# A change to a kernel

A Trainium2 kernel in Tile for eight cores. Each change is traced through the code before it is run; then its result is given, and at the end why.

## The inputs

From the reference program:

~~~python
kernel_name = 'mk_hybrid_d1_jaxref_r8_85cd35'
~~~

The reference program's inputs, by name, type and shape, before any split over the cores:

~~~text
L0_attn_a_x: bfloat16 [2, 2048, 128]
L0_attn_a_Wqkv: bfloat16 [384, 128]
L0_attn_a_Wproj: bfloat16 [128, 128]
L0_attn_a_bproj: bfloat16 [128]
L0_attn_b_W_pe: bfloat16 [8, 62]
L0_attn_b_b_pe: bfloat16 [62]
L0_attn_b_stt_energy: bfloat16 [1, 16, 1, 31]
L0_attn_b_W_fc: bfloat16 [128, 128]
L0_attn_b_gamma: bfloat16 [128]
L0_attn_b_beta: bfloat16 [128]
L0_ffn_ln_gamma: bfloat16 [128]
L0_ffn_ln_beta: bfloat16 [128]
L0_ffn_router_w: bfloat16 [8, 128]
L0_ffn_w12: bfloat16 [8, 1024, 128]
L0_ffn_w3: bfloat16 [8, 128, 512]
~~~

## The kernel

This version passes the check below. Parts that the changes do not touch are left out, as marked.

~~~python
from contextlib import ExitStack, contextmanager
import concourse.bass as bass
from concourse import mybir
from concourse.libnrt import PhysicalAddress, get_dma_mask_from_physical
from concourse.masks import make_identity
from concourse.replica_groups import logical_to_physical_core_id
BF = mybir.dt.bfloat16
F32 = mybir.dt.float32
I32 = mybir.dt.int32
U32 = mybir.dt.uint32
AF = mybir.ActivationFunctionType
ALU = mybir.AluOpType
AX = mybir.AxisListType
ET = mybir.EngineType
ALL = [list(range(8))]
NT = 4
CAP = 1280.0
def input_shard_spec():
    return {
        "L0_attn_a_x": ("core_a", ("core_b", "hbm"), None),
        "L0_ffn_w12": (None, ("core_a", "core_b", "hbm"), None),
        "L0_ffn_w3": (None, ("core_a", "core_b", "hbm"), None),
    }
def kernel(tc, ins, outs):
    nc = tc.nc
    ins = {k: v[:] for k, v in ins.items()}
    V, S, G, T = nc.vector, nc.scalar, nc.gpsimd, nc.tensor
    def flat(ap):
        return ap.rearrange("p a b -> p (a b)")
    @contextmanager
    def after(*engines):
        with ExitStack() as st:
            for e in engines:
                prev = next((i for i in reversed(nc.cur_bb.bb.instructions) if i.engine == e), None)
                if prev is not None:
                    st.enter_context(tc.issue_after(prev))
            yield
    @contextmanager
    def ordered(*engines):
        bb = nc.cur_bb
        last = bb.bb.instructions[-1]
        yield
        assert nc.cur_bb is bb
        traced = bb.bb.instructions
        start = next(k for k in reversed(range(len(traced))) if traced[k] is last) + 1
        prev = {}
        for i in traced[start:]:
            if i.engine in engines:
                if i.engine in prev:
                    tc.add_manual_dep(i, prev[i.engine].name, mybir.DependencyInfo(mybir.DependencyClass.NoSync, mybir.DependencyReason.DATA), reason="ordered")
                prev[i.engine] = i
    def spin(n, ps):
        for _ in range(n):
            T.matmul(ps, ident[:], ident[:], start=True, stop=True, skip_group_check=True)
    def warm(n, bank):
        jk = banks[bank].tile([128, 1024], BF, name="jk", tag="bank")
        for _ in range(n):
            T.transpose(jk[:, 0:128], ident[:], ident[:])
    STRICT = (ET.PE, ET.DVE, ET.Activation)
    with (
        tc.sbuf_pool(name="const", bufs=1) as cp,
        tc.sbuf_pool(name="work", bufs=2) as wp,
        tc.sbuf_pool(name="one", bufs=1) as op,
        ExitStack() as psum,
    ):
        banks = [psum.enter_context(tc.psum_pool(name=f"bank{i}", bufs=1, reuse_waits="tile")) for i in range(8)]
        class Rot:
            def __init__(self, *idx):
                self.idx, self.k = idx, 0
            def tile(self, shape, dtype, name, tag=None):
                p = banks[self.idx[self.k % len(self.idx)]]
                self.k += 1
                return p.tile(shape, dtype, name=name, tag="bank")
        xb = cp.tile([128, NT, 128], BF, name="xb")
        nc.sync.dma_start(out=xb[:].rearrange("p (a b) c -> p a (b c)", b=2), in_=ins["L0_attn_a_x"].rearrange("o (a p b) c -> p (o a) (b c)", p=128, b=2))
        wq_raw = cp.tile([128, 3, 128], BF, name="wq_raw")
        nc.scalar.dma_start(out=wq_raw[:], in_=ins["L0_attn_a_Wqkv"].rearrange("(j e) c -> e j c", e=128))
        w12_raw = cp.tile([128, 8, 128], BF, name="w12_raw")
        nc.sync.dma_start(out=w12_raw[:], in_=ins["L0_ffn_w12"].rearrange("e f d -> f e d"))
        w3_raw = cp.tile([128, 512], BF, name="w3_raw")
        nc.scalar.dma_start(out=w3_raw[:], in_=ins["L0_ffn_w3"].rearrange("e d f -> (e d) f"))
        wp_raw = cp.tile([128, 128], BF, name="wp_raw")
        nc.sync.dma_start(out=wp_raw[:], in_=ins["L0_attn_a_Wproj"])
        bproj_row = cp.tile([1, 128], BF, name="bproj_row")
        nc.sync.dma_start(out=bproj_row[:], in_=ins["L0_attn_a_bproj"].unsqueeze(0))
        ident = cp.tile([128, 128], BF, name="ident")
        make_identity(nc, ident[:])
        eps = cp.tile([128, 3], F32, name="eps")
        for i, v in enumerate((1e-5, 1e-10, 1e-6)):
            V.memset(eps[:, i : i + 1], v)
        nident = cp.tile([128, 128], BF, name="nident")
        ones = cp.tile([128, 128], BF, name="ones")
        V.memset(ones[:], 1.0)
        maskh = cp.tile([128, 16], BF, name="maskh")
        G.memset(maskh[:], 1.0)
        G.affine_select(out=maskh[:], in_=maskh[:], pattern=[[-8, 16]], compare_op=ALU.is_ge, fill=0.0, base=0, channel_multiplier=1)
        G.affine_select(out=maskh[:], in_=maskh[:], pattern=[[8, 16]], compare_op=ALU.is_ge, fill=0.0, base=7, channel_multiplier=-1)
        mask8 = cp.tile([128, 16, 8], BF, name="mask8")
        G.tensor_copy(mask8[:], maskh[:].unsqueeze(2).broadcast_to([128, 16, 8]))
        pid = G.partition_id()
        i8 = cp.tile([128, 8], I32, name="i8")
        G.iota(i8[:], pattern=[[1, 8]], base=0, channel_multiplier=0)
        r8 = cp.tile([128, 8], F32, name="r8")
        G.tensor_copy(r8[:], i8[:])
        i84 = cp.tile([128, 2, 4], I32, name="i84")
        G.iota(i84[:], pattern=[[0, 2], [1, 4]], base=0, channel_multiplier=0)
        q8 = cp.tile([128, 8], F32, name="q8")
        G.tensor_copy(q8[:], flat(i84[:]))
        pidf = cp.tile([128, 1], F32, name="pidf")
        G.tensor_copy(pidf[:], r8[:, bass.ds(pid, 1)])
        qf = cp.tile([128, 1], F32, name="qf")
        G.tensor_copy(qf[:], q8[:, bass.ds(pid, 1)])
        b4f = cp.tile([128, 1], F32, name="b4f")
        G.tensor_tensor(b4f[:], pidf[:], qf[:], ALU.subtract)
        b4e = cp.tile([128, 1], F32, name="b4e")
        G.tensor_scalar(b4e[:], b4f[:], 4.0, None, ALU.add)
        ge4 = cp.tile([128, 8], F32, name="ge4")
        G.tensor_scalar(ge4[:], r8[:], b4f[:], None, ALU.is_ge)
        sel_bt = cp.tile([128, 8], F32, name="sel_bt")
        G.tensor_scalar(sel_bt[:], r8[:], b4e[:], None, ALU.is_lt)
        G.tensor_tensor(sel_bt[:], sel_bt[:], ge4[:], ALU.mult)
        def stat_tiles(nm):
            return (
                op.tile([128, NT, 6], F32, name=nm + "st"),
                op.tile([128, NT, 2], F32, name=nm + "mv"),
                op.tile([128, NT], F32, name=nm + "rs"),
            )
        def stat(s, xt, n):
            V.bn_stats(s[0][:, n, :], xt[:, n, :])
            V.bn_aggr(s[1][:, n, :], s[0][:, n, :])
        def rstd(s, mul, which, a=0, b=NT):
            S.activation(s[2][:, a:b], s[1][:, a:b, 1], AF.Abs_reciprocal_sqrt, bias=eps[:, which : which + 1], scale=mul)
        def preload(func, after):
            d = wp.tile([128, 1], F32, name="dummy")
            S.activation(d[:], after, func)
        def norm(out, xt, s, n, eng=None):
            (eng or V).tensor_scalar(out, xt, s[1][:, n, 0:1], s[2][:, n : n + 1], ALU.subtract, ALU.mult)
        def late_consts(c):
            tri2 = c["tri2"] = cp.tile([128, 2, 256], BF, name="tri2")
            for b in range(2):
                G.affine_select(out=tri2[:, b, :].rearrange("p (u v) -> p u v", u=2), in_=ones[:].unsqueeze(1).broadcast_to([128, 2, 128]), pattern=[[128, 2], [1, 128]], compare_op=ALU.is_ge, fill=0.0, base=-b, channel_multiplier=-2)
            pm1f = cp.tile([128, 1], F32, name="pm1f")
            G.tensor_scalar(pm1f[:], pidf[:], -1.0, None, ALU.add)
            selp = c["selp"] = cp.tile([128, 2, 8], F32, name="selp")
# ... lines 145 to 148 left out
            base_s = cp.tile([128, 1], F32, name="base_s")
            G.tensor_scalar(base_s[:], qf[:], 512.0, None, ALU.mult)
            iu = cp.tile([128, 5], I32, name="iu")
            G.iota(iu[:], pattern=[[128, 5]], base=-29, channel_multiplier=1)
            cntf = cp.tile([128, 5], F32, name="cntf")
            G.tensor_scalar(cntf[:], iu[:], base_s[:], None, ALU.add)
            posm = cp.tile([128, 1], F32, name="posm")
# ... lines 156 to 158 left out
            c["invc"] = cp.tile([128, 640], F32, name="invc")
            wblk = c["wblk"] = cp.tile([128, 62, 16], BF, name="wblk")
            G.tensor_tensor(wblk[:], wpe_rep[:].unsqueeze(2).broadcast_to([128, 62, 16]), maskh[:].unsqueeze(1).broadcast_to([128, 62, 16]), ALU.mult)
            bpeh = cp.tile([1, 62], BF, name="bpeh")
            G.tensor_copy(bpeh[:, 31:62], bpe_row[:, 31:62])
            G.tensor_scalar(bpeh[:, 0:31], bpe_row[:, 0:31], 0.5, None, ALU.mult)
            c["brow"] = cp.tile([128, 62, 16], BF, name="brow")
            c["bpeh"] = bpeh
            c["sttk"] = cp.tile([128, 31, 16], BF, name="sttk")
            CW = c["CW"] = cp.tile([128, 16, 8, 2, 9], BF, name="CW")
            cwo = c["cwo"] = cp.tile([128, 128], BF, name="cwo")
            G.memset(cwo[:], 1.0)
            band = c["band"] = cp.tile([128, 192], BF, name="band")
            G.memset(band[:], 0.0)
            G.affine_select(out=band[:], in_=band[:], pattern=[[1, 192]], compare_op=ALU.not_equal, fill=1.0, base=-62, channel_multiplier=-1)
            c["oall"] = op.tile([128, 8, 2, 256], BF, name="oall")
            c["cid"] = cp.tile([128, 544, 2], BF, name="cid")
            G.memset(c["cid"][:, 542:544, :], 0.0)
        def late_pieces(c):
            rcn = cp.tile([128, 5], F32, name="rcn")
            dg = c["dg"] = cp.tile([128, 5, 128], F32, name="dg")
            def counts():
                V.reciprocal(rcn[:], c["cntf"][:])
                V.tensor_tensor(rcn[:, 0:1], rcn[:, 0:1], c["posm"][:], ALU.mult)
            def diag(*js):
                def f():
                    for j in js:
                        G.tensor_scalar(dg[:, j, :], identf[:], rcn[:, j : j + 1], None, ALU.mult)
                return f
            def one(i):
                return lambda: G.tensor_scalar(c["CW"][:, :, :, i, 8:9].rearrange("p a b c -> p (a b) c"), c["cwo"][:].unsqueeze(2), par[:, i : i + 1], None, ALU.mult)
            def brow():
                G.tensor_scalar(nident[:], ident[:], -1.0, None, ALU.mult)
                G.memset(c["brow"][:], 0.0)
                G.tensor_copy(c["brow"][0:1], c["bpeh"][:].unsqueeze(2).broadcast_to([1, 62, 16]))
            def sttk():
                G.tensor_copy(c["sttk"][:], stt_hk[:].rearrange("p h k -> p k h"))
            return {11: brow, 12: sttk, 13: counts, 15: diag(0), 17: diag(1), 18: diag(2), 20: diag(3), 22: diag(4), 26: one(0), 28: one(1)}
        rep8 = cp.tile([8, 16, 8], BF, name="rep8")
        G.tensor_copy(rep8[:], ident[0:8, 0:8].unsqueeze(1).broadcast_to([8, 16, 8]))
        wf_raw = cp.tile([128, 128], BF, name="wf_raw")
        rt_raw = cp.tile([8, 128], BF, name="rt_raw")
        lngb_b = cp.tile([128, 2], BF, name="lngb_b")
        wpe8 = cp.tile([8, 62], BF, name="wpe8")
        bpe_row = cp.tile([1, 62], BF, name="bpe_row")
        stt_hk = cp.tile([128, 16, 31], BF, name="stt_hk")
        gb_bc = cp.tile([128, 2, 128], BF, name="gb_bc")
        with after(ET.SP):
            nc.sync.dma_start(out=rt_raw[:], in_=ins["L0_ffn_router_w"])
            nc.sync.dma_start(out=wpe8[:], in_=ins["L0_attn_b_W_pe"])
            nc.sync.dma_start(out=wf_raw[:], in_=ins["L0_attn_b_W_fc"])
            nc.sync.dma_start(out=lngb_b[:, 0:1], in_=ins["L0_ffn_ln_gamma"].unsqueeze(1))
            nc.sync.dma_start(out=lngb_b[:, 1:2], in_=ins["L0_ffn_ln_beta"].unsqueeze(1))
            nc.sync.dma_start(out=bpe_row[:], in_=ins["L0_attn_b_b_pe"].unsqueeze(0))
            nc.sync.dma_start(out=flat(stt_hk[:]), in_=ins["L0_attn_b_stt_energy"].rearrange("a h b k -> (a b) (h k)").broadcast_to([128, 496]))
            nc.sync.dma_start(out=gb_bc[:, 0, :], in_=ins["L0_attn_b_gamma"].unsqueeze(0).broadcast_to([128, 128]))
            nc.sync.dma_start(out=gb_bc[:, 1, :], in_=ins["L0_attn_b_beta"].unsqueeze(0).broadcast_to([128, 128]))
        W12 = cp.tile([128, 8, 8, 128], BF, name="W12")
        W3 = cp.tile([128, 8, 4, 128], BF, name="W3")
        kve = op.tile([128, 8, 9], F32, name="kve")
        x1 = op.tile([128, NT, 128], F32, name="x1")
        s1 = stat_tiles("m1")
        C = {}
        identf = cp.tile([128, 128], F32, name="identf")
        lngb = cp.tile([128, 2], F32, name="lngb")
        ebase = cp.tile([128, 4], F32, name="ebase")
        onesf = cp.tile([128, 128], F32, name="onesf")
        tri_s = cp.tile([128, 128], BF, name="tri_s")
        tri = cp.tile([128, 128], BF, name="tri")
        sel_lt = cp.tile([128, 8], F32, name="sel_lt")
        wpe_rep = cp.tile([128, 62], BF, name="wpe_rep")
        wfcT = cp.tile([128, 128], BF, name="wfcT")
        rtT = cp.tile([128, 8], BF, name="rtT")
        par = cp.tile([128, 2], F32, name="par")
        alt = cp.tile([1, 2, 128], BF, name="alt")
        def pool_consts():
            make_identity(nc, identf[:])
            G.tensor_copy(lngb[:], lngb_b[:])
            G.memset(onesf[:], 1.0)
            G.memset(ebase[:], 2.718281828459045)
            G.affine_select(out=tri[:], in_=ones[:], pattern=[[1, 128]], compare_op=ALU.is_ge, fill=0.0, base=0, channel_multiplier=-1)
            G.affine_select(out=tri_s[:], in_=ones[:], pattern=[[1, 128]], compare_op=ALU.is_ge, fill=0.0, base=-1, channel_multiplier=-1)
            G.tensor_scalar(sel_lt[:], r8[:], pidf[:], None, ALU.is_lt)
        pp0, pp1, pj0, pj1, pt_ = Rot(0, 1), Rot(3, 4), Rot(2), Rot(5), Rot(6, 7)
        if True:
            wqT = cp.tile([128, 3, 128], BF, name="wqT")
            xn = op.tile([128, NT, 128], BF, name="xn")
            xnT = op.tile([128, 512], BF, name="xnT")
            phik = op.tile([128, NT, 128], BF, name="phik")
            vx = op.tile([128, NT, 129], BF, name="vx")
            phiq = op.tile([128, 512], BF, name="phiq")
            w12m = cp.tile([128, 8, 128], BF, name="w12m")
            w3m = cp.tile([128, 4, 128], BF, name="w3m")
            wprojT = cp.tile([128, 128], BF, name="wprojT")
            kvm = op.tile([128, 16, 8], F32, name="kvm")
            kvs = op.tile([128, 9], F32, name="kvs")
            sa = stat_tiles("a")
            def phi_act(ps):
                e = wp.tile([128, 512], BF, name="phie", bufs=3)[:, 0 : ps.shape[1]]
                S.activation(e, ps, AF.Exp)
                return e
            def phi_dve(out, ps, e):
                V.tensor_scalar(e, e, 1.0, None, ALU.min)
                V.scalar_tensor_tensor(out, ps, 0.0, e, ALU.max, ALU.add)
            with ordered(*STRICT):
                preload(AF.Abs_reciprocal_sqrt, eps[:, 0:1])
                pt = pt_.tile([128, 1024], BF, name="pt", tag="t")
                for j in range(3):
                    T.transpose(pt[:, 128 * j : 128 * j + 128], wq_raw[:, j, :], ident[:])
                S.copy(flat(wqT[:]), pt[:, 0:384])
                V.memset(vx[:, :, 128:129], 1.0)
                for n in range(NT):
# ... lines 271 to 273 left out
                rstd(sa, 1.0, 0)
                preload(AF.Exp, sa[2][:, 0:1])
                ptx = [pt_.tile([128, 1024], BF, name=f"ptx{i}", tag="t") for i in range(2)]
                for n in range(NT):
                    norm(xn[:, n, :], xb[:, n, :], sa, n)
                    T.transpose(ptx[n // 2][:, 128 * (n % 2) : 128 * (n % 2) + 128], xn[:, n, :], ident[:])
                V.tensor_copy(xnT[:, 0:256], ptx[0][:, 0:256])
                S.copy(xnT[:, 256:512], ptx[1][:, 0:256])
                kps = [p_.tile([128, 2, 128], F32, name=f"kps{i}", tag="p") for i, p_ in enumerate((pp0, pp1))]
                for n in range(NT):
                    T.matmul(kps[n // 2][:, n % 2, :], xnT[:, 128 * n : 128 * n + 128], wqT[:, 1, :], start=True, stop=True)
                vps = pp0.tile([128, 512], F32, name="vps", tag="p")
                for n in range(NT):
                    T.matmul(vps[:, 128 * n : 128 * n + 128], xnT[:, 128 * n : 128 * n + 128], wqT[:, 2, :], start=True, stop=True)
                ek = [phi_act(flat(kps[i][:])) for i in range(2)]
                S.copy(vx[:, :, 0:128], vps[:].rearrange("p (n c) -> p n c", n=NT))
                for i in range(2):
                    phi_dve(phik[:, 2 * i : 2 * i + 2, :].rearrange("p n c -> p (n c)"), flat(kps[i][:]), ek[i])
                pt12 = pt_.tile([128, 1024], BF, name="pt12", tag="t")
                for e in range(8):
                    T.transpose(pt12[:, 128 * e : 128 * e + 128], w12_raw[:, e, :], ident[:])
                S.copy(flat(w12m[:]), pt12[:])
                qps = pp1.tile([128, 512], F32, name="qps", tag="p")
                T.matmul(qps[:], wqT[:, 0, :], xnT[:], start=True, stop=True)
                kvps = pp0.tile([128, 129], F32, name="kvps", tag="p")
# ... lines 299 to 305 left out
                pt3 = pt_.tile([128, 1024], BF, name="pt3", tag="t")
                for c in range(4):
                    T.transpose(pt3[:, 128 * c : 128 * c + 128], w3_raw[:, 128 * c : 128 * c + 128], ident[:])
                T.transpose(pt3[:, 512:640], wp_raw[:], ident[:])
                S.copy(flat(w3m[:]), pt3[:, 0:512])
                S.copy(wprojT[:], pt3[:, 512:640])
                preload(AF.Abs_reciprocal_sqrt, eps[:, 0:1])
                prj = [p_.tile([128, 2, 128], F32, name=f"prj{i}", tag="prj") for i, p_ in enumerate((pj0, pj1))]
                for n in range(NT):
                    T.matmul(prj[n // 2][:, n % 2, :], ident[:], xb[:, n, :], start=(n % 2 == 0), stop=False, skip_group_check=True)
                for n in range(NT):
                    T.matmul(prj[n // 2][:, n % 2, :], ones[0:1, :], bproj_row[:], start=False, stop=False, skip_group_check=True)
                ptw = pt_.tile([128, 1024], BF, name="ptw", tag="t")
                T.transpose(ptw[:, 0:128], wf_raw[:], ident[:])
                T.transpose(ptw[:, 128:136], rt_raw[:], ident[0:8, 0:8])
                V.memset(alt[:], 0.0)
                V.memset(alt[:, 0, 0:128:2], 1.0)
                V.memset(alt[:, 1, 1:128:2], 1.0)
                wrp = pp1.tile([128, 64], F32, name="wrp", tag="p")
# ... lines 325 to 334 left out
                def send12(i):
                    cc.remote_dma_broadcast_einops(W12[:, :, 2 * i : 2 * i + 2, :], w12m[:, 2 * i : 2 * i + 2, :], remote_sem=s[i], repeat="R p e f -> S p R e f")
# ... lines 337 to 348 left out
            with ordered(*STRICT):
                kvt = op.tile([128, 8, 9], F32, name="kvt")
                V.tensor_tensor(kvt[:], kve[:], sel_bt[:].unsqueeze(2).broadcast_to([128, 8, 9]), ALU.mult)
                kvsum = op.tile([128, 9], F32, name="kvsum")
                V.tensor_reduce(kvsum[:], kvt[:].rearrange("p r f -> p f r"), AX.X, ALU.add)
                KS = op.tile([128, 128], BF, name="KS")
                V.tensor_scalar(KS[:], flat(mask8[:]), kvsum[:, 8:9], None, ALU.mult)
                warm(14, 6)
                KV = op.tile([128, 16, 8], BF, name="KV")
                V.tensor_tensor(KV[:], kvsum[:, 0:8].unsqueeze(1).broadcast_to([128, 16, 8]), mask8[:], ALU.mult)
                attT = op.tile([128, 512], BF, name="attT")
                dn, oo = [], []
                for i in range(2):
                    d_ = (pp0, pp1)[i].tile([128, 256], F32, name=f"dn{i}", tag="p")
                    T.matmul(d_[:], KS[:], phiq[:, 256 * i : 256 * i + 256], start=True, stop=True)
                    dn.append(d_)
                for i in range(2):
                    o_ = (pp0, pp1)[i].tile([128, 256], F32, name=f"oo{i}", tag="p")
# ... lines 367 to 369 left out
                for i in range(2):
                    cs_ = slice(256 * i, 256 * i + 256)
                    dq = wp.tile([128, 256], F32, name="dq")
# ... lines 373 to 386 left out
                xh1 = op.tile([128, NT, 128], F32, name="xh")
                def x1_copy(i):
                    S.copy(x1[:, 2 * i : 2 * i + 2, :], prj[i][:])
                for n in range(NT):
                    norm(xh1[:, n, :], prj[n // 2][:, n % 2, :], s1, n)
        def moe(xh, nm, xin, done, hook=None, first=None, act_half=1, split=False, ahead=2):
# ... lines 393 to 395 left out
            N = len(items)
# ... lines 397 to 401 left out
            with ordered(*STRICT):
                ptf = [pm.tile([128, 256], F32, name=f"ptf{i}", tag="m") for i in range(2)]
                xT = op.tile([128, 512], BF, name="xT")
                xTb = op.tile([128, 512], F32, name="xTb")
                xlo = op.tile([128, 512], BF, name="xlo")
# ... lines 407 to 410 left out
                def early_mm(ks, half=slice(0, 256)):
                    for k in ks:
                        early[k] = (pg.tile([128, 512], F32, name="g", tag="g"), pu.tile([128, 512], F32, name="u", tag="u"))
                        if not act_half and k == 0:
                            spin(7, early[k][0][:, 256:384])
                        for j in range(2):
                            T.matmul(early[k][j][:, half], W12[:, 4 * j + k, 0, :], xT[:, half], start=True, stop=True)
# ... lines 418 to 435 left out
                gate = op.tile([128, NT, 8], F32, name="gate")
                acc = op.tile([128, NT, 128], F32, name=nm + "acc")
                def ffn1(k):
# ... lines 439 to 444 left out
                    g = (g0 or pg.tile([128, 512], F32, name="g", tag="g"))[:, 0:w]
                    T.matmul(g[:, v], W12[:, c, e, :], xT[:, t], start=True, stop=True)
                    sg = wp.tile([128, 512], BF, name="sg", bufs=4)[:, 0:w]
                    S.activation(sg, g, AF.Silu)
                    u = (u0 or pu.tile([128, 512], F32, name="u", tag="u"))[:, 0:w]
                    T.matmul(u[:, v], W12[:, 4 + c, e, :], xT[:, t], start=True, stop=True)
                    if k == 31 and not split:
                        ub = wp.tile([128, 256], BF, name="ub")
                        S.copy(ub[:], u[:, 256:512])
                        u = u, ub
                    if k in (1, 3, 5, 7):
                        ub = wp.tile([128, 512], BF, name="ub")
# ... lines 457 to 459 left out
                def hmul(k):
                    sg, u = hs[k]
                    h = wp.tile([128, 512], BF, name="h", bufs=9)[:, 0 : sg.shape[1]]
                    if k == 31 and not split:
                        V.tensor_tensor(h[:, 0:256], sg[:, 0:256], u[0][:, 0:256], ALU.mult)
                        h1 = wp.tile([128, 256], BF, name="h1", bufs=1)
                        G.tensor_tensor(h1[:], sg[:, 256:512], u[1][:], ALU.mult)
                        hs[k] = h, h1
                        return
                    V.tensor_tensor(h, sg, u, ALU.mult)
                    hs[k] = h
                def ffn2(k):
                    e, c, a = items[k]
                    if a == 1 and c == 0:
                        ys[e] = pu.tile([128, NT, 128], F32, name="yl", tag="u")
                    elif e not in ys:
                        ys[e] = pm.tile([128, NT, 128], F32, name="y", tag="m")
# ... lines 477 to 485 left out
                def evacuate(e, i):
                    y = ys[e]
                    if i == 0 or e not in yws:
                        yws[e] = wp.tile([128, NT, 128], F32, name="yw", bufs=3)
                    for n in (2 * i, 2 * i + 1):
                        S.activation(yws[e][:, n, :], y[:, n, :], AF.Copy, scale=gate[:, n, e : e + 1])
                    if e >= 5:
                        half = slice(2 * i, 2 * i + 2)
                        G.tensor_tensor(acc[:, half, :], yws[e][:, half, :], acc[:, half, :], ALU.add)
                    elif i == 1:
                        G.tensor_tensor(acc[:], yws[e][:], (xin if e == 0 else acc)[:], ALU.add)
                lg = pm.tile([128, NT, 8], F32, name="lg", tag="m")
                cps = pm.tile([128, NT + 1, 8], F32, name="cps", tag="m")
                lgs = op.tile([128, NT, 8], F32, name="lgs")
                srt = op.tile([128, NT, 8], F32, name="srt")
                sri = op.tile([128, NT, 8], U32, name="sri")
                idx = op.tile([128, NT, 2], F32, name="idx")
                oh = op.tile([128, 2, NT, 8], F32, name="oh")
                mask = op.tile([128, NT, 8], BF, name="mask")
                posl = op.tile([128, NT + 1, 8], F32, name="posl")
                cev = op.tile([128, 8, 8], F32, name=nm + "cev")
                d2 = op.tile([128, NT], F32, name="d2")
                sm = op.tile([128, NT], F32, name="sm")
                p12 = op.tile([128, 2, NT], F32, name="p12")
                gw = op.tile([128, 2, NT, 8], F32, name="gw")
                cm = op.tile([128, 8, 8], F32, name="cm")
                pre = op.tile([128, 8], F32, name="pre")
                kept = op.tile([128, NT, 8], F32, name="kept")
                def r_low(i):
                    if True:
                        V.scalar_tensor_tensor(xlo[:, 256 * i : 256 * i + 256], ptf[i][:], lngb[:, 0:1], xTb[:, 256 * i : 256 * i + 256], ALU.mult, ALU.subtract)
                def r_logits(i):
                    for n in (2 * i, 2 * i + 1):
                        T.matmul(lg[:, n, :], xT[:, 128 * n : 128 * n + 128], rtT[:], start=True, stop=False)
                        T.matmul(lg[:, n, :], xlo[:, 128 * n : 128 * n + 128], rtT[:], start=False, stop=True)
                def r_max():
                    V.tensor_scalar(lgs[:], lg[:], -1e4, 1e4, ALU.max, ALU.min)
                    for n in range(NT):
                        V.max(srt[:, n, :], lgs[:, n, :])
                def r_index():
                    for n in range(NT):
                        V.max_index(sri[:, n, :], srt[:, n, :], lgs[:, n, :])
                    G.tensor_copy(idx[:], sri[:, :, 0:2])
                def r_onehot():
                    V.tensor_tensor(
                        oh[:].rearrange("p k n e -> p n k e"),
                        r8[:].unsqueeze(1).unsqueeze(1).broadcast_to([128, NT, 2, 8]),
                        idx[:].unsqueeze(3).broadcast_to([128, NT, 2, 8]),
                        ALU.is_equal,
                    )
                    G.tensor_tensor(mask[:], oh[:, 0], oh[:, 1], ALU.add)
# ... lines 537 to 549 left out
                def r_exchange():
                    V.tensor_copy(posl[:], cps[:])
                    with tc.collective(replica_groups=ALL, shared_outs=[cev[:]], sems=1) as cc:
                        (rsem,) = cc.sems
                        cc.remote_dma_broadcast_einops(cev[:], posl[:, NT, :], remote_sem=rsem, repeat="R p f -> S p R f")
                        cc.wait_inc(rsem, 16, acquire=[cev[:]])
                def r_gate():
                    V.reciprocal(p12[:, 0], sm[:])
                    G.tensor_tensor(p12[:, 1], d2[:], p12[:, 0], ALU.mult)
                    G.tensor_tensor(gw[:], oh[:], p12[:].unsqueeze(3).broadcast_to([128, 2, NT, 8]), ALU.mult)
                    G.tensor_tensor(gate[:], gw[:, 0], gw[:, 1], ALU.add)
                def r_prefix():
                    G.tensor_tensor(cm[:], cev[:], sel_lt[:].unsqueeze(2).broadcast_to([128, 8, 8]), ALU.mult)
                    V.tensor_reduce(pre[:], cm[:].rearrange("p r e -> p e r"), AX.X, ALU.add)
                    V.tensor_scalar(pre[:], pre[:], -1.0, CAP - 0.5, ALU.mult, ALU.add)
                def r_kept():
                    V.tensor_tensor(kept[:], posl[:, 0:NT, :], pre[:].unsqueeze(1).broadcast_to([128, NT, 8]), ALU.is_lt)
                    G.tensor_tensor(gate[:], gate[:], kept[:], ALU.mult)
                steps = {1: [lambda: r_low(0)], 2: [lambda: r_logits(0), lambda: r_low(1)], 3: [lambda: r_logits(1), r_max], 4: [r_index], 5: [r_onehot], 6: [r_count], 7: [r_exchange], 8: [r_gate], 9: [r_prefix], 10: [r_kept]}
                todo, k2, freed = [], 0, {-2: 0, -1: 0}
                for j in range(N + 4):
# ... lines 571 to 577 left out
                    if j >= 11:
# ... lines 579 to 593 left out
                        if split and j == N:
                            for n in (2, 3):
                                V.scalar_tensor_tensor(acc[:, n, :], ys[6][:, n, :], gate[:, n, 6:7], acc[:, n, :], ALU.mult, ALU.add)
                        for _ in range(2 if j < 13 else 1):
                            if todo:
                                e, i = todo.pop(0)
# ... lines 600 to 602 left out
                    n2 = 0
                    lag = (3 if k < 28 else 1) if split else (3 if k < 28 else 4)
                    while k2 < min(N, j) and at[k2] <= k - lag and (items[k2][0] in ys or freed.get(items[k2][0] - 2, 99) <= k) and (n2 < 2 or k > 29):
                        ffn2(k2)
                        k2 += 1
# ... lines 608 to 612 left out
                def last(a):
                    for b in range(2):
                        T.matmul(ys[7][:, 2 * a + b, :], hs[31][a][:, 128 * b : 128 * b + 128], W3[:, :, 3, 112:128], start=False, stop=True, skip_group_check=True)
                if not split:
                    done(ys[7], acc, gate, last)
                else:
                    for e, a in finished:
                        assert e == 7
                        done(a, ys[7], acc, gate)
        x2 = op.tile([128, NT, 128], F32, name="x2")
        sb = stat_tiles("b")
        def done1(y, acc, gate, last):
            last(0)
            last(1)
            preload(AF.Abs_reciprocal_sqrt, eps[:, 0:1])
            def add(n):
                V.scalar_tensor_tensor(x2[:, n, :], y[:, n, :], gate[:, n, 7:8], acc[:, n, :], ALU.mult, ALU.add)
            def bn(n):
                V.bn_stats(sb[0][:, n, :], x2[:, n, :])
            def ag(n):
                V.bn_aggr(sb[1][:, n, :], sb[0][:, n, :])
            for f, n in ((add, 0), (add, 1), (bn, 0), (add, 2), (bn, 1), (ag, 0), (add, 3), (ag, 1), (bn, 2), (bn, 3), (ag, 2), (ag, 3)):
                f(n)
                if f is ag and n % 2:
                    rstd(sb, 1.0, 0, n - 1, n + 1)
        moe(xh1, "m1", x1, done1, late_pieces(C), x1_copy)
        x3 = op.tile([128, NT, 128], F32, name="x3")
        s2 = stat_tiles("m2")
        tri2, selp, invc, wblk, brow, sttk, _, CW, band, cid = (C[k] for k in ("tri2", "selp", "invc", "wblk", "brow", "sttk", "par", "CW", "band", "cid"))
        xh2 = op.tile([128, NT, 128], F32, name="xh2")
        dg = C["dg"]
        pg, pu, pt_, pm = Rot(0, 1), Rot(2, 3), Rot(4, 5), Rot(6, 7)
        with ordered(*STRICT):
            ipss = []
            for h_ in range(2):
                ips = pt_.tile([128, 512], F32, name="ips", tag="m")
                w_ = 512 if h_ == 0 else 128
                T.matmul(ips[:, 0:w_], onesf[:], dg[:].rearrange("p a b -> p (a b)")[:, 512 * h_ : 512 * h_ + w_], start=True, stop=True)
                ipss.append(ips)
            for h_ in range(2):
                w_ = 512 if h_ == 0 else 128
                S.copy(invc[:, 512 * h_ : 512 * h_ + w_], ipss[h_][:, 0:w_])
            preload(AF.Tanh, sb[2][:, 2:3])
            warm(8, 0)
            ybh = op.tile([128, NT, 128], BF, name="ybh")
            ybl = op.tile([128, NT, 128], BF, name="ybl")
            yb = op.tile([128, NT, 128], F32, name="yb")
            x2b = op.tile([128, NT, 128], F32, name="x2b")
            cs = pm.tile([128, 512], F32, name="cs", tag="m")
            for n in range(NT):
# ... lines 663 to 667 left out
                T.matmul(cs[:, 256 * a : 256 * a + 256], ybh[:, n, :], tri2[:, b, :], start=(n == 0), stop=(b == 1))
            warm(8, 1)
            tail = op.tile([128, 30], F32, name="tail")
            V.tensor_copy(tail[:], cs[:, 482:512])
            te = op.tile([128, 8, 30], F32, name="te")
# ... lines 673 to 679 left out
            def g_mm(n):
                gp = pg.tile([128, 496], F32, name="gp", tag="g")
                T.matmul(gp[:], ones[:], brow[:, 31:62, :].rearrange("p k h -> p (k h)"), start=True, stop=False)
                gps.append(gp)
            def d_mm(n):
                dps = pu.tile([128, 496], F32, name="dps", tag="u")
                T.matmul(dps[:], ones[:], brow[:, 0:31, :].rearrange("p k h -> p (k h)"), start=True, stop=False)
                dpss.append(dps)
            def bias_mm(n):
                g_mm(n)
                d_mm(n)
            eps_ = {}
            def e_stt(n):
                eps_[n] = banks[(7, 6, 4, 5)[n]].tile([128, 31, 16], F32, name="ep", tag="bank")
                T.matmul(eps_[n][:], ident[:], sttk[:], start=True, stop=False, skip_group_check=True)
            bias_mm(0)
            bias_mm(1)
            e_stt(0)
            warm(10, 5)
            jp = op.tile([128, 2, 8], F32, name="jp")
            pre2 = op.tile([128, 2], F32, name="pre2")
            ciT = op.tile([128, 512], BF, name="ciT")
            cih = op.tile([128, 30], BF, name="cih")
# ... lines 703 to 710 left out
            def windows_pe(hb):
                pw = banks[7 - hb].tile([128, 8, 128], BF, name="pw", tag="bank")
                for b in range(8):
                    w0 = 64 * (8 * hb + b)
                    T.transpose(pw[:, b, :], cidf[:, w0 : w0 + 128], ident[:])
                return pw
            def windows_act(hb, pw, i, eng):
                pwv = pw[:].rearrange("p b (i q d) -> p b i q d", i=2, q=8)[:, :, i]
                dst = CW[:, 8 * hb : 8 * hb + 8, :, i, 0:8]
                if eng is S:
                    S.activation(dst, pwv, AF.Copy, scale=par[:, i : i + 1])
                else:
                    eng.tensor_scalar(dst, pwv, par[:, i : i + 1], None, ALU.mult)
            cv = op.tile([128, NT, 128], BF, name="cv")
            cvT = op.tile([128, 512], BF, name="cvT")
            vg = op.tile([128, NT, 128], F32, name="vg")
            sc = stat_tiles("c")
            Bts = []
            def gate_mm(n):
                T.matmul(gps[n][:], ciT[:, 128 * n : 128 * n + 128], wblk[:, 31:62, :].rearrange("p k h -> p (k h)"), start=False, stop=True)
            def dyn_mm(n):
                T.matmul(dpss[n][:], ciT[:, 128 * n : 128 * n + 128], wblk[:, 0:31, :].rearrange("p k h -> p (k h)"), start=False, stop=True)
            def e_tanh(n):
                ths[n] = wp.tile([128, 496], BF, name="th")
                S.activation(ths[n][:], gps[n][:], AF.Tanh, scale=0.5)
            def e_mul(n):
                ens[n] = wp.tile([128, 31, 16], BF, name="en", bufs=4)
                V.scalar_tensor_tensor(ens[n][:].rearrange("p k h -> p (k h)"), ths[n][:], 1.0, dpss[n][:], ALU.add, ALU.mult)
            def e_add(n):
                T.matmul(eps_[n][:], ident[:], ens[n][:], start=False, stop=True, skip_group_check=True)
            mxs = {}
            def e_max(n):
                mxs[n] = wp.tile([128, 16], BF, name="mx", bufs=4)
                V.tensor_reduce(mxs[n][:], eps_[n][:].rearrange("p k h -> p h k"), AX.X, ALU.max)
            def e_sub(n):
                T.matmul(eps_[n][:], nident[:], mxs[n][:].unsqueeze(1).broadcast_to([128, 31, 16]), start=False, stop=True, skip_group_check=True)
            def e_exp(n):
                we = wes[n] = wp.tile([128, 31, 16], BF, name="we", bufs=4)
                S.activation(we[:].rearrange("p k h -> p (k h)"), eps_[n][:].rearrange("p k h -> p (k h)"), AF.Exp)
            wes, wps, wTs, ats = {}, {}, {}, {}
            def w_trans(n):
                wps[n] = banks[3 * (n % 2)].tile([128, 8, 128], BF, name="wps", tag="bank")
                wev = wes[n][:].rearrange("p k (i q) -> p q (k i)", q=8)
                for q in range(8):
                    T.transpose(wps[n][0:62, q, :], wev[:, q, :], ident[:])
            def w_copy(n, q, eng):
                if n not in wTs:
                    wTs[n] = wp.tile([64, 8, 128], BF, name="wT")
                half = slice(4 * q, 4 * q + 4)
                (eng.copy if eng is S else eng.tensor_copy)(wTs[n][0:62, half, :], wps[n][0:62, half, :])
            shs = {}
            def w_shift(n, hf):
                wv = wTs[n][:].rearrange("p q (b s) -> p q b s", s=32)
                ps = shs[n, hf] = banks[1 + hf].tile([128, 16, 8, 4], F32, name="sh", tag="bank")
                for k in range(16):
                    t = 16 * hf + k
                    T.matmul(ps[:, k], band[0:62, 62 - 2 * t : 190 - 2 * t], wv[0:62, :, :, t], start=True, stop=True, skip_group_check=True)
            def w_at(n, hf, eng):
                if n not in ats:
                    ats[n] = wp.tile([128, 8, 4, 32], BF, name="at")
                dst = ats[n][:, :, :, 16 * hf : 16 * hf + 16]
                for i in range(2):
                    qs = slice(4 * i, 4 * i + 4)
                (eng.copy if eng is S else eng.tensor_copy)(dst, shs[n, hf][:].rearrange("p s q b -> p q b s"))
            gate_mm(0)
            dyn_mm(0)
            G.tensor_copy(cid[:, 30:542, :], ciT[:].unsqueeze(2).broadcast_to([128, 512, 2]))
            G.tensor_copy(cid[:, 0:30, :], cih[:].unsqueeze(2).broadcast_to([128, 30, 2]))
            e_tanh(0)
            gate_mm(1)
# ... lines 781 to 802 left out
            e_sub(1)
            dyn_mm(3)
            e_exp(1)
            e_mul(2)
            e_add(2)
            w_trans(0)
            w_copy(0, 0, S)
            w_copy(0, 1, S)
            e_mul(3)
            e_max(2)
            e_add(3)
            w_trans(1)
            e_sub(2)
            e_exp(2)
            pw0 = windows_pe(0)
            e_max(3)
            e_sub(3)
            e_exp(3)
            for i in range(2):
                windows_act(0, pw0, i, V)
            w_shift(0, 0)
            w_shift(0, 1)
            w_at(0, 0, V)
            w_copy(1, 0, S)
            w_copy(1, 1, V)
            w_at(0, 1, S)
            w_trans(2)
            pw1 = windows_pe(1)
            for n in range(1, NT):
                norm(yb[:, n, :], x2[:, n, :], sb, n, G)
            G.tensor_tensor(ybl[:], yb[:], ybh[:], ALU.subtract)
            G.tensor_tensor(x2b[:], x2[:], gb_bc[:, 1:2, :].broadcast_to([128, NT, 128]), ALU.add)
            fcs, pos, ptcs = {}, {}, {}
            def c_res(a):
                fc = banks[6 + a // 2].tile([128, 2, 128], F32, name="fc", tag="bank")
                for n in (a, a + 1):
                    T.matmul(fc[:, n - a, :], ident[:], ybh[:, n, :], start=(n == a), stop=False, skip_group_check=True)
                    T.matmul(fc[:, n - a, :], ident[:], ybl[:, n, :], start=False, stop=False, skip_group_check=True)
                    fcs[n] = fc[:, n - a, :]
            def c_conv(n, w=0):
                at = ats[n]
                bank = banks[4].tile([128, 512], F32, name="po", tag="bank")
                pos[n] = po = bank[:, 0:144].rearrange("p (q i m) -> p q i m", q=8, i=2)
                spin(w, bank[:, 256:384])
                for q in range(8):
                    for b in range(4):
                        T.matmul(po[32 * b : 32 * b + 32, q].rearrange("p i m -> p (i m)"), at[:, q, b, :], CW[:, 4 * n + b, q].rearrange("p i m -> p (i m)"), start=True, stop=True, tile_position=(0, 32 * b))
            def c_norm(n):
                po = pos[n]
                rc = wp.tile([128, 8, 2], F32, name="rc")
                V.reciprocal(rc[:], po[:, :, :, 8])
                V.tensor_tensor(cv[:, n, :].rearrange("p (i q d) -> p q i d", i=2, q=8), po[:, :, :, 0:8], rc[:].unsqueeze(3).broadcast_to([128, 8, 2, 8]), ALU.mult)
            def c_ft(n, w=0):
                ptcs[n] = banks[5].tile([128, 1024], BF, name="ptc", tag="bank")
                for _ in range(w):
                    T.transpose(ptcs[n][:, 512:640], ident[:], ident[:])
                T.transpose(ptcs[n][:, 0:128], cv[:, n, :], ident[:])
                S.copy(cvT[:, 128 * n : 128 * n + 128], ptcs[n][:, 0:128])
            def c_fm(n):
                a, b = divmod(n, 2)
                T.matmul(fcs[n], cvT[:, 256 * a + b : 256 * a + 256 : 2], wfcT[:], start=False, stop=True, skip_group_check=True)
            def c_stat(a):
                for n in (a, a + 1):
                    V.bn_stats(sc[0][:, n, :], fcs[n])
                for n in (a, a + 1):
                    V.bn_aggr(sc[1][:, n, :], sc[0][:, n, :])
            def c_rs(a):
                rstd(sc, 1.0, 2, a, a + 2)
            def c_vg(*ns):
                for n in ns:
                    V.scalar_tensor_tensor(vg[:, n, :], fcs[n], sc[1][:, n, 0:1], gb_bc[:, 0, :], ALU.subtract, ALU.mult)
            def c_x3(a):
                for n in (a, a + 1):
                    V.scalar_tensor_tensor(x3[:, n, :], vg[:, n, :], sc[2][:, n : n + 1], x2b[:, n, :], ALU.mult, ALU.add)
            def c_x3s(a):
                for n in (a, a + 1):
                    V.bn_stats(s2[0][:, n, :], x3[:, n, :])
                for n in (a, a + 1):
                    V.bn_aggr(s2[1][:, n, :], s2[0][:, n, :])
                rstd(s2, 1.0 + 1e-5, 1, a, a + 2)
            nb = op.tile([128, 2], F32, name="nb")
            def c_xh_act():
                V.scalar_tensor_tensor(nb[:], s2[1][:, 0:2, 0], -1.0, s2[2][:, 0:2], ALU.mult, ALU.mult)
                for n in range(2):
                    S.activation(xh2[:, n, :], x3[:, n, :], AF.Identity, bias=nb[:, n : n + 1], scale=s2[2][:, n : n + 1])
            def c_xh(a):
                for n in (a, a + 1):
                    norm(xh2[:, n, :], x3[:, n, :], s2, n)
            warm(18, 1)
            c_conv(0)
            w_shift(1, 0)
            w_shift(1, 1)
            for i in range(2):
                windows_act(1, pw1, i, V)
            w_copy(2, 0, S)
            w_at(1, 0, S)
            c_norm(0)
            w_copy(2, 1, V)
            w_at(1, 1, V)
            w_trans(3)
            c_ft(0)
            c_conv(1)
            c_norm(1)
            w_shift(2, 0)
            w_shift(2, 1)
            w_copy(3, 0, S)
            w_copy(3, 1, V)
            w_at(2, 0, S)
            w_at(2, 1, V)
            c_res(0)
            c_ft(1)
            preload(AF.Abs_reciprocal_sqrt, eps[:, 0:1])
            c_conv(2)
            c_norm(2)
            w_shift(3, 0)
            w_shift(3, 1)
            c_fm(0)
            c_fm(1)
            w_at(3, 0, S)
            w_at(3, 1, V)
            c_stat(0)
            c_rs(0)
            c_res(2)
            c_ft(2, 3)
            c_vg(0)
            c_conv(3)
            c_norm(3)
            c_vg(1)
            c_ft(3, 3)
            c_fm(2)
            c_fm(3)
            warm(26, 5)
            c_x3(0)
            c_x3s(0)
            c_stat(2)
            c_rs(2)
            c_xh_act()
            c_vg(2, 3)
            c_x3(2)
            c_x3s(2)
            preload(AF.Silu, s2[2][:, 2:3])
            c_xh(2)
        ob = op.tile([128, NT, 128], BF, name="ob")
        def done2(a, y, acc, gate):
            for n in (2 * a, 2 * a + 1):
                V.scalar_tensor_tensor(ob[:, n, :], y[:, n, :], gate[:, n, 7:8], acc[:, n, :], ALU.mult, ALU.add)
        moe(xh2, "m2", x3, done2, act_half=0, split=True, ahead=3)
        oall = C["oall"]
        of = outs[0][:].rearrange("b (r a p e) c -> p (b r) a (e c)", r=4, a=2, e=2)
        with tc.collective(replica_groups=ALL, shared_outs=[oall[:]], sems=4) as cc:
            for arm in tc.SwitchCoreId([ET.Pool, ET.SP]):
                rank = arm.logical % 8
                base = arm.logical - rank
                node = arm.node_id_4
                def addr(r):
                    return PhysicalAddress.from_phys(logical_to_physical_core_id(base + r, node), node_id=node)
                def mask(r):
                    return get_dma_mask_from_physical(addr(r).phys, addr(0).phys)
                root = addr(0)
                for a in range(2 if rank else 0):
                    cc.remote_dma(oall[:, rank, a], ob[:, 2 * a : 2 * a + 2, :].rearrange("p b c -> p (b c)"), remote_sem=cc.sems[2 * a + rank // 4], pid=root.pnc, routing_id=root.rid, dma_engine_mask=mask(rank))
                if rank == 0:
# ... lines 965 to 968 left out
                    for a in range(2):
                        nc.sync.dma_start(out=of[:, 0, a], in_=flat(ob[:, 2 * a : 2 * a + 2, :]))
                        for r0, r1 in ((1, 4), (4, 8)):
                            nc.sync.dma_start(out=of[:, r0:r1, a], in_=oall[:, r0:r1, a])
~~~

## The check

Each version is built for the chip and then run in the instruction-level simulator with its race detector on. The run must end, and the outputs must be finite and agree with the reference within bounds. A version can fail by a data race, a semaphore race, a deadlock, NaN or inf, wrong values, a read of memory that it has not written, or a refusal by the build. The simulator fills memory that was never written with NaN and refuses most reads of bytes that still belong to an earlier tile. Tile gives a tile its slot at its first write; tiles of one tag take their slots in the order in which the code first writes them, while other ready work may be reordered; a deadlock over slots is found when the kernel is built.

## Change 1, to the kernel above

~~~diff
--- before.py
+++ after.py
@@ -169,8 +169,14 @@
             cwo = c["cwo"] = cp.tile([128, 128], BF, name="cwo")
             G.memset(cwo[:], 1.0)
             band = c["band"] = cp.tile([128, 192], BF, name="band")
-            G.memset(band[:], 0.0)
-            G.affine_select(out=band[:], in_=band[:], pattern=[[1, 192]], compare_op=ALU.not_equal, fill=1.0, base=-62, channel_multiplier=-1)
+            bnd = cp.tile([64, 192], BF, name="bnd")
+            G.memset(bnd[:], 0.0)
+            G.affine_select(out=bnd[:], in_=bnd[:], pattern=[[1, 192]], compare_op=ALU.not_equal, fill=1.0, base=-62, channel_multiplier=-1)
+            for i in range(2):
+                nc.sync.dma_start(out=band[64 * i : 64 * i + 64, :], in_=bnd[:])
+            c["we"] = [cp.tile([128, 8, 64], BF, name=f"we{n}") for n in range(NT)]
+            for n in range(NT):
+                G.memset(c["we"][n][:, :, 62:64], 0.0)
             c["oall"] = op.tile([128, 8, 2, 256], BF, name="oall")
             c["cid"] = cp.tile([128, 544, 2], BF, name="cid")
             G.memset(c["cid"][:, 542:544, :], 0.0)
@@ -745,32 +751,28 @@
             def e_sub(n):
                 T.matmul(eps_[n][:], nident[:], mxs[n][:].unsqueeze(1).broadcast_to([128, 31, 16]), start=False, stop=True, skip_group_check=True)
             def e_exp(n):
-                we = wes[n] = wp.tile([128, 31, 16], BF, name="we", bufs=4)
-                S.activation(we[:].rearrange("p k h -> p (k h)"), eps_[n][:].rearrange("p k h -> p (k h)"), AF.Exp)
-            wes, wps, wTs, ats = {}, {}, {}, {}
+                S.activation(wes[n][:, :, 0:62].rearrange("p q j -> p j q"), eps_[n][:].rearrange("p k (i q) -> p (k i) q", i=2), AF.Exp)
+            wes, wps, wTs, ats = C["we"], {}, {}, {}
             def w_trans(n):
-                wps[n] = banks[3 * (n % 2)].tile([128, 8, 128], BF, name="wps", tag="bank")
-                wev = wes[n][:].rearrange("p k (i q) -> p q (k i)", q=8)
-                for q in range(8):
-                    T.transpose(wps[n][0:62, q, :], wev[:, q, :], ident[:])
-            def w_copy(n, q, eng):
-                if n not in wTs:
-                    wTs[n] = wp.tile([64, 8, 128], BF, name="wT")
-                half = slice(4 * q, 4 * q + 4)
-                (eng.copy if eng is S else eng.tensor_copy)(wTs[n][0:62, half, :], wps[n][0:62, half, :])
+                wps[n] = banks[n % 2].tile([128, 8, 128], BF, name="wps", tag="bank")
+                for q in range(4):
+                    T.transpose(wps[n][:, q, :], wes[n][:, 2 * q : 2 * q + 2, :].rearrange("p q j -> p (q j)"), ident[:])
+            def w_copy(n, eng):
+                wTs[n] = wp.tile([128, 4, 128], BF, name="wT", bufs=4)
+                (eng.copy if eng is S else eng.tensor_copy)(wTs[n][:], wps[n][:, 0:4, :])
             shs = {}
             def w_shift(n, hf):
                 wv = wTs[n][:].rearrange("p q (b s) -> p q b s", s=32)
-                ps = shs[n, hf] = banks[1 + hf].tile([128, 16, 8, 4], F32, name="sh", tag="bank")
+                ps = shs[n, hf] = banks[2 + hf].tile([128, 16, 8, 4], F32, name="sh", tag="bank")
                 for k in range(16):
                     t = 16 * hf + k
-                    T.matmul(ps[:, k], band[0:62, 62 - 2 * t : 190 - 2 * t], wv[0:62, :, :, t], start=True, stop=True, skip_group_check=True)
+                    for r in range(2):
+                        rows = slice(64 * r, 64 * r + 64)
+                        T.matmul(ps[:, k].rearrange("p (c r) b -> p r c b", r=2)[:, r], band[rows, 62 - 2 * t : 190 - 2 * t], wv[rows, :, :, t], start=True, stop=True, tile_position=(64 * r, 0), skip_group_check=True)
             def w_at(n, hf, eng):
                 if n not in ats:
                     ats[n] = wp.tile([128, 8, 4, 32], BF, name="at")
                 dst = ats[n][:, :, :, 16 * hf : 16 * hf + 16]
-                for i in range(2):
-                    qs = slice(4 * i, 4 * i + 4)
                 (eng.copy if eng is S else eng.tensor_copy)(dst, shs[n, hf][:].rearrange("p s q b -> p q b s"))
             gate_mm(0)
             dyn_mm(0)
@@ -806,28 +808,29 @@
             e_mul(2)
             e_add(2)
             w_trans(0)
-            w_copy(0, 0, S)
-            w_copy(0, 1, S)
+            w_copy(0, S)
+            w_trans(1)
+            w_copy(1, S)
             e_mul(3)
             e_max(2)
             e_add(3)
-            w_trans(1)
+            pw0 = windows_pe(0)
             e_sub(2)
             e_exp(2)
-            pw0 = windows_pe(0)
             e_max(3)
+            w_shift(0, 0)
             e_sub(3)
             e_exp(3)
+            w_shift(0, 1)
             for i in range(2):
                 windows_act(0, pw0, i, V)
-            w_shift(0, 0)
-            w_shift(0, 1)
             w_at(0, 0, V)
-            w_copy(1, 0, S)
-            w_copy(1, 1, V)
             w_at(0, 1, S)
             w_trans(2)
-            pw1 = windows_pe(1)
+            w_trans(3)
+            w_copy(2, V)
+            w_copy(3, S)
+            w_shift(1, 0)
             for n in range(1, NT):
                 norm(yb[:, n, :], x2[:, n, :], sb, n, G)
             G.tensor_tensor(ybl[:], yb[:], ybh[:], ALU.subtract)
@@ -888,46 +891,39 @@
             def c_xh(a):
                 for n in (a, a + 1):
                     norm(xh2[:, n, :], x3[:, n, :], s2, n)
-            warm(18, 1)
             c_conv(0)
-            w_shift(1, 0)
             w_shift(1, 1)
-            for i in range(2):
-                windows_act(1, pw1, i, V)
-            w_copy(2, 0, S)
-            w_at(1, 0, S)
+            w_at(1, 0, V)
+            w_at(1, 1, S)
+            pw1 = windows_pe(1)
             c_norm(0)
-            w_copy(2, 1, V)
-            w_at(1, 1, V)
-            w_trans(3)
             c_ft(0)
+            windows_act(1, pw1, 0, S)
+            windows_act(1, pw1, 1, V)
+            w_shift(2, 0)
             c_conv(1)
+            w_shift(2, 1)
+            w_at(2, 0, V)
+            w_at(2, 1, S)
             c_norm(1)
-            w_shift(2, 0)
-            w_shift(2, 1)
-            w_copy(3, 0, S)
-            w_copy(3, 1, V)
-            w_at(2, 0, S)
-            w_at(2, 1, V)
+            preload(AF.Abs_reciprocal_sqrt, eps[:, 0:1])
             c_res(0)
+            w_shift(3, 0)
             c_ft(1)
-            preload(AF.Abs_reciprocal_sqrt, eps[:, 0:1])
             c_conv(2)
+            w_shift(3, 1)
+            w_at(3, 0, V)
+            w_at(3, 1, V)
             c_norm(2)
-            w_shift(3, 0)
-            w_shift(3, 1)
             c_fm(0)
             c_fm(1)
-            w_at(3, 0, S)
-            w_at(3, 1, V)
             c_stat(0)
             c_rs(0)
             c_res(2)
-            c_ft(2, 3)
-            c_vg(0)
+            c_ft(2)
             c_conv(3)
             c_norm(3)
-            c_vg(1)
+            c_vg(0, 1)
             c_ft(3, 3)
             c_fm(2)
             c_fm(3)
~~~

### Trace

**Step 1. Hunks in order.**
1. `late_consts`: `band` is no longer memset on Pool. A new `bnd` [64,192] is built on Pool and two SP DMAs copy it to `band` partitions 0-63 and 64-127. Four const tiles `we0`..`we3` [128,8,64] BF appear, with columns 62:64 memset to zero.
2. `e_exp` writes `wes[n][:, :, 0:62]` through a permuted pattern. `w_trans` does four transposes of 128 columns into bank `n % 2` (was bank 0 or 3). `w_copy` copies [128,4,128] whole, tag `wT` bufs 4. `w_shift` uses bank `2 + hf` (was `1 + hf`) and issues two 64-row matmuls per `k`, with `tile_position=(64 * r, 0)`. A dead loop leaves `w_at`.
3. Call order before the yb norms: `w_trans(1)`, `w_trans(3)`, the copies, `pw0`, `w_shift(0, 0)`, `w_shift(0, 1)` and `w_shift(1, 0)` move; `pw1` leaves.
4. Call order of the conv stage: `warm(18, 1)` goes, shifts interleave with convs, and `pw1` uses bank 6 later.

**Step 2. Is `band` right in both halves?** `affine_select` on `bnd` evaluates column − p − 62 and fills 1 where that is zero, so row p has its one at column p + 62, p = 0..63. DMA i=0 lands on partitions 0-63 and i=1 on 64-127, so all 128 rows are written, each half a copy of the other. Rows 62 and 63 of each half carry a one too; they meet wT rows 62, 63 (and 126, 127), which come from the zeroed columns of `we`. The two DMAs read a Pool result and precede a PE read, both tracked through tiles. Values agree.

**Step 3. Does `e_exp` put the right elements in `we`?** The input `eps_[n]` is [128,31,16]; `p k (i q) -> p (k i) q` has steps k=16, i=8, so (k i) merges to step 8, count 62, and q has step 1. The output `p q j -> p j q` is [128,62,8] with j step 1, q step 64. Shapes agree, j = 2k+i as in the old `wev`. The read is PSUM on ScalarE and the write is bf16 SBUF, both legal. Columns 62:64 come from `G.memset`, so no NaN enters the transposes.

**Step 4. Transpose and copy.** For q=0 the input is `we[:, 0:2, :]`, 128 contiguous columns; the output partition is 64·r + j for head q' = 2c + r with c = 0. For c=3 it covers q' = 6, 7. The output is `wps[:, 0:4, :]`, BF, 1 KiB in one bank, fully written. `w_copy` reads exactly those four blocks, all 128 partitions. Nothing unwritten is read here.

**Step 5. Do the banks free in time?**
Banks 0 and 1 held `gp` tiles of n=2, 3; their last readers, `e_tanh(2)` and `e_tanh(3)`, are not in the printed calls, so they sit in the omitted lines 781-802, before `w_trans(0)`. Exact order there is unseen, but both precede in trace order.
Banks 2 and 3 held `dps` for n=2, 3, last read by `e_mul(2)` and `e_mul(3)`; `w_shift(0, 0)` and `w_shift(0, 1)` come after `e_mul(3)`.
`w_trans(2)` and `w_trans(3)` follow the copies 0 and 1. `w_shift(1, 0)` follows `w_at(0, 0)`; `w_shift(1, 1)` follows `w_at(0, 1)`; shifts 2 and 3 likewise follow the preceding `w_at`.
Bank 6: `pw1` follows `e_exp(1)`, and `c_res(0)` follows both `windows_act(1, ...)`. Bank 4 for `c_conv(0)` follows `e_exp(2)`; bank 5 for `c_ft(0)` follows `e_exp(3)`. No cycle is visible.

**Step 6. SBUF rotation and `CW`.** `wT` bufs 4 hold n=0..3, each written once. `at` has two slots: at(2) is first written after `c_conv(0)`, at(3) after `c_conv(1)`. `c_conv(1)` reads CW heads 4-7, from `pw0`; `c_conv(2)` reads heads 8-11, written by `windows_act(1, ...)` before it. Size: the `we` set goes from 4×992 to 4×1024 bytes, `wT` stays at 4096, and `bnd` adds 384. Growth is about half a KiB.

**Step 7. Column targets in `w_shift`.** `ps[:, k]` is [128,8,4]; `p (c r) b -> p r c b` then `[:, r]` selects [128,4,4], heads 2c+r. For k=0, r=0: columns of q=0,2,4,6, all b, at offsets 0-3, 8-11, 16-19, 24-27. For r=1: offsets 4-7, 12-15, 20-23, 28-31. They are disjoint and fill 32 columns. At k=15 the columns are 480-511, the end of the 2 KiB bank. The moving operand `wv[rows, :, :, t]` is [64,4,4] and the stationary `band[rows, 62-2t : 190-2t]` is [64,128]; at t=31 it is 0:128, at t=0 it is 62:190, within 192. Each is `start=True, stop=True` with no accumulation, so the cleared written-bits do no harm. The arithmetic is sound.

**Step 8. Are the two row tiles ordered on the bank?** With n=0, hf=0, k=0 the PE queue gets:
- r=0: rows 0-63, `tile_position=(0, 0)`, output partitions 0-127 of bank 2, 16 fp32 columns;
- r=1: rows 64-127, `tile_position=(64, 0)`, output partitions 0-127 of bank 2, 16 other fp32 columns.
Then k=1, r=0, and so on to k=15: 32 matmuls alternating row tiles, all to the one tile `sh` in bank `2 + hf`.
Can they run at the same time? The Trainium skill's TensorE page states that matmuls in different row groups run concurrently, starting about 4 ns apart. The Trainium skill's PSUM page states that different row tiles must not access one bank at once, that software must synchronise them, and that two such writes into one bank × quadrant raise `PSUM_COLLISION` at 4 or more fp32 columns. Here there are 16, and every quadrant is shared. Disjoint columns do not help, since the rule goes by bank and quadrant.

**Step 9. Does anything synchronise them?** `ordered(*STRICT)` adds only `DependencyClass.NoSync` edges, so it fixes issue order on PE and gives no wait. Tile's bank tracking serialises pairs of different engines; two TensorE instructions get queue order only, with row tiles the named exception. There is no read of `sh` between the r=0 and r=1 matmuls that could force a semaphore. In-order starts and completions do not close it either: the two streams overlap. The old version used rows 0-61 for every shift, one row tile, so the exposure is new.

**Step 10. Remaining places.** `c_conv` keeps column tiles, with K=128, so it adds no row-tile pair. Removing `warm(18, 1)` drops only junk transposes in bank 1. `c_ft(2)` without spins loses nothing that is read.

**Step 11. Weighing.** Values, initialisation, slots and operand shapes close as far as the printed lines go. The `w_shift` pair does not close: from the first k of `w_shift(0, 0)`, two unsynchronised row tiles write one PSUM bank, repeated in all eight shift calls. It depends on no omitted line. The forecast is a PSUM bank conflict reported as a data race.

Verdict before the run: it fails with a data race (chance of passing: 7 in 100).

### Result

The version failed with a data race.

~~~text
concourse.bass_interp.WorkerRaceCondition: Worker process crashed during simulation: 1 (exit code 1), 2 (exit code 1), 3 (exit code 1), 4 (exit code 1), 5 (exit code 1), 6 (exit code 1), 7 (exit code 1), 8 (exit code 1)
Worker 1 raised bass_rust.PsumBankConflict: PSUM bank conflict (core 0): PE WRITE(sh_1280) and the earlier PE WRITE(sh_1280) both use PSUM bank 2, partitions 0-31, and nothing orders them: the earlier instruction is PE instruction #840 and engine PE is only synchronized with PE instructions through #810. PSUM collision: two Tensor Engine matmuls from different row tiles (stationary operands at SBUF partitions 0 and 64, tiling mode 64x128) write the same PSUM bank quadrant (partitions 0-127 and 0-127) without ordering. The PE array runs different row tiles of one tiling mode concurrently; on tr [cut]
Prior Instruction I-1281 :  PE Matmult wait:S[Activation_88]>=103 out=[dt.float32@sh_1280_set:[[512, 128], [8, 4], [1, 4]]] in=[dt.bfloat16@wT_1253_set:[[512, 64], [32, 16]], dt.bfloat16@band_390_set+62:[[192, 64], [1, 128]]] start_tensor_calc=True stop_tensor_calc=True tile_size=(64, 128) tile_position=(0, 0) ldweights=False  layer=timed_kernel
Current Instruction I-1282 :  PE Matmult out=[dt.float32@sh_1280_set+4:[[512, 128], [8, 4], [1, 4]]] in=[dt.bfloat16@wT_1253_set+32768:[[512, 64], [32, 16]], dt.bfloat16@band_390_set+12350:[[192, 64], [1, 128]]] start_tensor_calc=True stop_tensor_calc=True tile_size=(64, 128) tile_position=(64, 0) ldweights=False  layer=timed_kernel
Prior Instruction Traceback:
File "kernel.py", line 821, in kernel
w_shift(0, 0)
File "kernel.py", line 771, in w_shift
T.matmul(ps[:, k].rearrange("p (c r) b -> p r c b", r=2)[:, r], band[rows, 62 - 2 * t : 190 - 2 * t], wv[rows, :, :, t], start=True, stop=True, tile_position=(64 * r, 0), skip_group_check=True)
Current 
~~~

## Trying a fix

Step 8 found this fault: the message's I-1281 and I-1282 are its r=0 and r=1 matmuls at k=0 of `w_shift(0, 0)`, row tiles 0 and 64, both in `sh_1280`, bank 2. A repair must give each row tile its own bank; the message is cut after "on tr".

~~~diff
--- before.py
+++ after.py
@@ -764,15 +764,17 @@
             def w_shift(n, hf):
                 wv = wTs[n][:].rearrange("p q (b s) -> p q b s", s=32)
-                ps = shs[n, hf] = banks[2 + hf].tile([128, 16, 8, 4], F32, name="sh", tag="bank")
+                if hf == 0:
+                    for r in range(2):
+                        shs[n, r] = banks[2 + r].tile([128, 32, 4, 4], F32, name="sh", tag="bank")
                 for k in range(16):
                     t = 16 * hf + k
                     for r in range(2):
                         rows = slice(64 * r, 64 * r + 64)
-                        T.matmul(ps[:, k].rearrange("p (c r) b -> p r c b", r=2)[:, r], band[rows, 62 - 2 * t : 190 - 2 * t], wv[rows, :, :, t], start=True, stop=True, tile_position=(64 * r, 0), skip_group_check=True)
-            def w_at(n, hf, eng):
+                        T.matmul(shs[n, r][:, t], band[rows, 62 - 2 * t : 190 - 2 * t], wv[rows, :, :, t], start=True, stop=True, tile_position=(64 * r, 0), skip_group_check=True)
+            def w_at(n, r, eng):
                 if n not in ats:
                     ats[n] = wp.tile([128, 8, 4, 32], BF, name="at")
-                dst = ats[n][:, :, :, 16 * hf : 16 * hf + 16]
-                (eng.copy if eng is S else eng.tensor_copy)(dst, shs[n, hf][:].rearrange("p s q b -> p q b s"))
+                dst = ats[n][:].rearrange("p (c r) b s -> p r c b s", r=2)[:, r]
+                (eng.copy if eng is S else eng.tensor_copy)(dst, shs[n, r][:].rearrange("p s c b -> p c b s"))
             gate_mm(0)
             dyn_mm(0)
~~~

Row tile 0 now writes only bank 2 and row tile 1 only bank 3, each 32 × 16 = 512 fp32 columns, exactly one bank. Both `w_at` calls of every n follow both its `w_shift` calls, and the next n's shifts follow both copies, so slots free in order. `dps` of n=3 leaves bank 3 at `e_mul(3)`, before `w_shift(0, 0)`. The copies have three free dimensions, as `windows_act` has. A fault hidden behind the first remains the main risk. Chance of passing: 85 in 100.

The patched version passed the check.

The run confirms that the pair no longer shares a bank and that the outputs agree; the patched version was not run on a chip. The patch cures the fault and keeps both row tiles. It gives up an overlap: `w_at(n, 0)` now waits for matmuls of both `w_shift` calls, and `w_shift(n + 1, 0)` waits for both copies of n. The printed code shows no other place to mend. A bank for each row tile is one repair, and not the only one, as "must" above has it: a wait that orders the two row tiles' writes, or a single row tile as before the change, also meets the rule.

## Why change 1 failed

The deciding rule stands in the Trainium skill's PSUM page: different row tiles of one tiling mode must not write one bank × quadrant unordered, and the hardware does not arbitrate. Before the change every shift used rows 0-61, one row tile, so queue order on PE was enough.

On a chip the fault is real: that page measures error 1004 for such a pair from 4 fp32 columns per matmul upward. This kernel on a chip: not run.

The trace in hindsight. The forecast was right. Steps 8 and 9 decided it, and both hold. Three steps misname an axis, without effect on the verdict. Step 6 calls `CW` 4-7 and 8-11 heads, although that axis is indexed by `4 * n + b` and counts window blocks. Steps 4 and 7 call `q` a head, although the 16 heads are split as `(i q)`, so one `q` stands for two heads. The indices themselves hold. Recounted and correct: 32 matmuls per call, eight calls, 16 columns each, and growth of 128 + 384 = 512 bytes.

Step 5 rested on omitted lines for the readers of banks 0 and 1. The failing version was built, so it had no deadlock over slots. Its run stopped at the first pair, so it does not confirm the values in steps 2 to 4. The patched version leaves those lines as they were and passed, which supports those layouts on the simulator. The column offsets of step 7 were replaced by the patch, so no run confirms them beyond k=0, whose offsets the message prints.

To carry over. When a change puts matmuls at different row positions of the array, check that no two row tiles of one tiling mode write the same PSUM bank and quadrant without a wait or an explicit drain between them. A bank for each row tile is the simple way. Disjoint columns and PE issue order do not protect two row tiles of one tiling mode that share a bank and quadrant.
